# A change to a kernel

A Trainium2 kernel in Tile for eight cores. Each change is traced through the code before it is run; then its result is given, and at the end why.

## The inputs

From the reference program:

~~~python
kernel_name = 'mk_seq_preln_d1_jaxref_r8_404764'
~~~

The reference program's inputs, by name, type and shape, before any split over the cores:

~~~text
L0_attn_hidden_states: bfloat16 [2, 2048, 128]
L0_attn_rel_pos: bfloat16 [1]
L0_attn_Wq: bfloat16 [128, 128]
L0_attn_Wk: bfloat16 [128, 128]
L0_attn_Wv: bfloat16 [128, 128]
L0_attn_Wo: bfloat16 [128, 128]
L0_ffn_Wg: bfloat16 [128, 8]
L0_ffn_W1: bfloat16 [8, 128, 256]
L0_ffn_W2: bfloat16 [8, 256, 128]
~~~

## The kernel

This version passes the check below.

~~~python
import numpy as np
import ml_dtypes
import concourse.bass as bass
from concourse import mybir
from concourse.masks import make_identity
N_HEADS = 8
SEG = 512
NT = 4
EPS = 1e-5
A = mybir.AluOpType
F = mybir.ActivationFunctionType
AX = mybir.AxisListType
BF = mybir.dt.bfloat16
FP = mybir.dt.float32
def input_shard_spec():
    return {"L0_attn_hidden_states": ("core_a", ("core_b", "hbm"), None)}
def _tables():
    gamma = 1.0 - np.exp2(-5.0 - np.arange(N_HEADS, dtype=np.float64))
    i = np.arange(64)
    diff = i[None, :] - i[:, None]
    amask = np.zeros((2, 64, 4, 64))
    for g in range(4):
        for par in range(2):
            amask[par, :, g, :] = np.where(diff >= 0, 0.25 * gamma[2 * g + par] ** np.maximum(diff, 0), 0.0)
    gh = np.repeat(gamma, 16)
    t = np.arange(SEG)
    kdec = gh[None, None, :] ** (-(128 * np.arange(NT)[None, :, None] + np.arange(128)[:, None, None] + 1.0))
    qdec = 0.25 * gh[:, None] ** (t[None, :] + 1.0)
    par_row = (np.arange(128) // 16) % 2
    smask = (par_row[:, None] == (np.arange(32) // 16)[None, :]).astype(np.float64)
    head = np.arange(128) // 16
    bmask = (head[:, None] == head[None, :]).astype(np.float64)
    kt_ = np.concatenate([kdec.reshape(128, -1), smask], axis=1)
    qt_ = np.concatenate([qdec, amask.reshape(128, -1), bmask], axis=1)
    coef = np.zeros((8, 128, 8, 128))
    for p in range(8):
        for r in range(8):
            if r // 4 == p // 4 and r < p:
                coef[p, np.arange(128), r, np.arange(128)] = gh ** (SEG * (p - r))
    return [a.astype(ml_dtypes.bfloat16) for a in (kt_, qt_, coef.reshape(8, 128, 1024))]
def kernel(tc, ins, outs):
    nc = tc.nc
    E = mybir.EngineType
    with tc.sbuf_pool(name="sb", bufs=1) as sb, tc.psum_pool(name="ps", bufs=2) as ps, tc.manual_schedule(
            engines={E.PE, E.DVE, E.Activation, E.Pool, E.SP}):
        allst = sb.tile([128, 8, 32], BF, name="allst")
        ev = [sb.tile([128, 8, 256], BF, name=f"ev{h}") for h in range(2)]
        with tc.collective(replica_groups=[list(range(8))], shared_outs=[allst[:], ev[0][:], ev[1][:]], sems=3) as cc:
            _body(tc, nc, ins, outs[0], sb, ps, cc, allst, ev)
def _body(tc, nc, ins, out, sb, ps, cc, allst, ev):
    x = ins["L0_attn_hidden_states"]
    kt_np, qt_np, ct_np = _tables()
    ktab = nc.inline_tensor(kt_np)
    qtab = nc.inline_tensor(qt_np)
    ctab = nc.inline_tensor(ct_np)
    V, S, G, T = nc.vector, nc.scalar, nc.gpsimd, nc.tensor
    if True:
        def bank(tag, dt=FP):
            return ps.tile([128, 512], dt, name="bank" + tag, tag=tag, bufs=4 if tag == "A" else 2)
        xb = sb.tile([128, NT, 128], BF, name="xb")
        nc.sync.dma_start(out=xb[:], in_=x[0].rearrange("(n p) d -> p n d", p=128))
        wr = sb.tile([128, 3, 128], BF, name="wr")
        nc.sync.dma_start(out=wr[:, 0, :], in_=ins["L0_attn_Wk"][:, :])
        nc.sync.dma_start(out=wr[:, 1, :], in_=ins["L0_attn_Wv"][:, :])
        kta = sb.tile([128, 544], BF, name="kta")
        nc.sync.dma_start(out=kta[:], in_=ktab[:, :])
        kdec = kta[:, 0:512]
        smask = kta[:, 512:544]
        nc.sync.dma_start(out=wr[:, 2, :], in_=ins["L0_attn_Wq"][:, :])
        qta = sb.tile([128, 896], BF, name="qta")
        nc.sync.dma_start(out=qta[:], in_=qtab[:, :])
        qdec = qta[:, 0:512]
        amask = qta[:, 512:768].rearrange("p (g c) -> p g c", g=4)
        bmask = qta[:, 768:896]
        wo = sb.tile([128, 128], BF, name="wo")
        nc.sync.dma_start(out=wo[:], in_=ins["L0_attn_Wo"][:, :])
        pid = nc.sync.partition_id()
        diag = sb.tile([128, 8, 128], BF, name="diag")
        nc.sync.dma_start(out=diag[:].rearrange("p r m -> p (r m)"),
                          in_=ctab[bass.ds(pid, 1), :, :].rearrange("o p r -> p (o r)"))
        wg = sb.tile([128, 8], BF, name="wg")
        nc.sync.dma_start(out=wg[:], in_=ins["L0_ffn_Wg"][:, :])
        w1 = sb.tile([128, 8, 128, 2], BF, name="w1")
        w2 = sb.tile([128, 8, 2, 128], BF, name="w2")
        w1f = w1[:].rearrange("p e q k -> p e (q k)")
        w2f = w2[:].rearrange("p e k d -> p e (k d)")
        w1d = ins["L0_ffn_W1"].rearrange("e d h -> d e h")
        w2d = ins["L0_ffn_W2"].rearrange("e (p k) d -> p e (k d)", k=2)
        def load(dst, src, q):
            nc.sync.dma_start(out=dst[:, 2 * q:2 * q + 2, :], in_=src[:, 2 * q:2 * q + 2, :])
        for q in range(4):
            load(w1f, w1d, q)
            load(w2f, w2d, q)
        S.preload_act_table_set("natural_log_exp_and_others")
        idb = sb.tile([128, 128], BF, name="idb")
        make_identity(nc, idb[:])
        ones = sb.tile([128, 1], BF, name="ones")
        G.memset(ones[:], 1.0 / 128)
        epsc = sb.tile([128, 1], FP, name="epsc")
        G.memset(epsc[:], EPS)
        vd = sb.tile([128, 8, 128], BF, name="vd")
        V.memset(vd[:], 0.0)
        cmat = sb.tile([128, 128], BF, name="cmat")
        V.tensor_scalar(cmat[:], idb[:], -1.0 / 128, None, op0=A.add)
        st = sb.tile([128, NT, 6], FP, name="st")
        mv = sb.tile([128, NT, 2], FP, name="mv")
        lnv = sb.tile([128, NT], FP, name="lnv")
        rs1 = sb.tile([128, NT], FP, name="rs1")
        xn = sb.tile([128, NT, 128], BF, name="xn")
        xr = sb.tile([128, 512], BF, name="xr")
        xt = sb.tile([128, 512], BF, name="xt")
        xrp = bank("B", BF)
        for n in range(NT):
            T.transpose(xrp[:, n * 128:(n + 1) * 128], xb[:, n, :], idb[:])
        for h in range(2):
            hs = slice(2 * h, 2 * h + 2)
            for n in (2 * h, 2 * h + 1):
                V.bn_stats(st[:, n, :], xb[:, n, :])
            for n in (2 * h, 2 * h + 1):
                V.bn_aggr(mv[:, n, :], st[:, n, :])
            S.activation(lnv[:, hs], mv[:, hs, 1], F.Ln, bias=epsc[:])
            S.activation(rs1[:, hs], lnv[:, hs], F.Exp, scale=-0.5)
        for h in range(2):
            b = bank("A", BF)
            for k in range(2):
                n = 2 * h + k
                V.tensor_scalar(xn[:, n, :], xb[:, n, :], mv[:, n, 0:1], rs1[:, n:n + 1], op0=A.subtract, op1=A.mult)
                T.transpose(b[:, k * 128:(k + 1) * 128], xn[:, n, :], idb[:])
            S.copy(xt[:, 256 * h:256 * h + 256], b[:, 0:256])
        pmask = sb.tile([128, 2], FP, name="pmask")
        G.tensor_copy(pmask[:], smask[:, 0:32:16])
        kd = sb.tile([128, NT, 128], BF, name="kd")
        vn = sb.tile([128, NT, 128], BF, name="vn")
        kb = bank("C")
        vb = bank("C")
        for n in range(NT):
            ns = slice(n * 128, n * 128 + 128)
            T.matmul(kb[:, ns], xt[:, ns], wr[:, 0, :], start=True, stop=True)
            T.matmul(vb[:, ns], xt[:, ns], wr[:, 1, :], start=True, stop=True)
        V.tensor_tensor(kd[:].rearrange("p n d -> p (n d)"), kb[:], kdec, op=A.mult)
        S.copy(vn[:].rearrange("p n d -> p (n d)"), vb[:])
        ktb = bank("A")
        T.matmul(ktb[:], wr[:, 0, :], xt[:], start=True, stop=True)
        kt2 = sb.tile([128, 8, 2, 64], BF, name="kt2")
        S.activation(kt2[:, :, 0, :], ktb[:].rearrange("p (c j) -> p c j", c=8), F.Copy, scale=pmask[:, 0:1])
        V.tensor_scalar(kt2[:, :, 1, :], ktb[:].rearrange("p (c j) -> p c j", c=8), pmask[:, 1:2], None, op0=A.mult)
        cgs = [slice(32 * g, 32 * g + 32) for g in range(4)]
        qtb = bank("A")
        s4 = bank("A")
        for n in range(NT):
            for g in range(4):
                T.matmul(s4[cgs[g], 0:32], kd[:, n, cgs[g]], vn[:, n, cgs[g]], start=(n == 0), stop=(n == NT - 1),
                         tile_position=(0, 32 * g))
        lst = sb.tile([128, 32], BF, name="lst")
        V.tensor_tensor(lst[:], s4[:, 0:32], smask, op=A.mult)
        inc0 = cc.remote_dma_broadcast_einops(allst[:], lst[:], remote_sem=cc.sems[0], repeat="R p f -> S p R f")
        cc.wait_inc(cc.sems[0], inc0, acquire=[allst[:]])
        T.matmul(qtb[:], wr[:, 2, :], xt[:], start=True, stop=True)
        q = sb.tile([128, 512], BF, name="q")
        S.copy(q[:], qtb[:])
        qd = sb.tile([128, 512], BF, name="qd")
        G.tensor_tensor(qd[:], q[:], qdec, op=A.mult)
        vdb = bank("B")
        for c in range(8):
            for par in range(2):
                T.matmul(vdb[64 * par:64 * par + 64, c * 64:c * 64 + 64], xt[:, c * 64:c * 64 + 64],
                         wr[:, 1, :].rearrange("p (g r e) -> p g r e", g=4, r=2)[:, :, par, :], start=True, stop=True,
                         tile_position=(0, 64 * par))
        for par in range(2):
            rows = slice(64 * par, 64 * par + 64)
            S.copy(vd[rows].rearrange("p c (g r e) -> p (c g) r e", g=4, r=2)[:, :, par, :],
                   vdb[rows, :].rearrange("p (c e) -> p c e", e=16))
        ab = [bank("A") for _ in range(4)]
        att = sb.tile([128, 4, 8, 64], BF, name="att")
        for g in range(4):
            for c in range(8):
                T.matmul(ab[g][:, c * 64:c * 64 + 64], kt2[cgs[g], c, :, :].rearrange("p a j -> p (a j)"),
                         q[cgs[g], c * 64:c * 64 + 64], start=True, stop=True, tile_position=(32 * g, 0))
        tb = bank("C")
        hb_ = bank("C")
        for n in range(3):
            T.matmul(tb[:, n * 128:n * 128 + 128], kd[:, n, :], vn[:, n, :], start=True, stop=True)
        for n in range(NT):
            T.matmul(hb_[:, n * 128:n * 128 + 128], kd[0:64, n, :], vn[0:64, n, :], start=True, stop=True)
        def mask_att(g):
            m = amask[:, g, :].unsqueeze(1).to_broadcast([128, 8, 64])
            if g == 3:
                raw = sb.tile([128, 8, 64], BF, name="raw")
                S.copy(raw[:].rearrange("p c i -> p (c i)"), ab[g][:])
                G.tensor_tensor(att[:, g], raw[:], m, op=A.mult)
            else:
                V.tensor_tensor(att[:, g], ab[g][:].rearrange("p (c i) -> p c i", c=8), m, op=A.mult)
        mask_att(0)
        mask_att(1)
        mask_att(3)
        mask_att(2)
        ssb = sb.tile([128, 7, 128], BF, name="ssb")
        V.tensor_tensor(ssb[:, 0:3, :], tb[:, 0:384].rearrange("p (m c) -> p m c", m=3),
                        bmask.unsqueeze(1).to_broadcast([128, 3, 128]), op=A.mult)
        V.tensor_tensor(ssb[:, 3:7, :], hb_[:].rearrange("p (m c) -> p m c", m=4),
                        bmask.unsqueeze(1).to_broadcast([128, 4, 128]), op=A.mult)
        S.copy(xr[:], xrp[:, 0:512])
        ob = bank("B")
        for g in range(4):
            for c in range(8):
                T.matmul(ob[cgs[g], c * 64:c * 64 + 64], vd[:, c, cgs[g]], att[:, g, c, :], start=(c == 0), stop=False,
                         tile_position=(0, 32 * g))
        for n in range(3):
            T.matmul(ob[:, 128 * n + 128:512], ssb[:, n, :], qd[:, 128 * n + 128:512], start=False, stop=False)
        for n in range(NT):
            hs = slice(n * 128 + 64, n * 128 + 128)
            T.matmul(ob[:, hs], ssb[:, 3 + n, :], qd[:, hs], start=False, stop=False)
        sip = bank("B")
        for r in range(8):
            T.matmul(sip[:, 0:32], diag[:, r, :], allst[:, r, :], start=(r == 0), stop=(r == 7))
        sin = sb.tile([128, 4, 32], BF, name="sin")
        V.tensor_tensor(sin[:], sip[:, 0:32].unsqueeze(1).to_broadcast([128, 4, 32]),
                        bmask.rearrange("p (g c) -> p g c", g=4), op=A.mult)
        T.matmul(ob[:], sin[:].rearrange("p g c -> p (g c)"), qd[:], start=False, stop=True)
        o = sb.tile([128, 512], BF, name="o")
        S.copy(o[:, 0:256], ob[:, 0:256])
        V.tensor_copy(o[:, 256:512], ob[:, 256:512])
        wsum = sb.tile([128, 1], FP, name="wsum")
        V.tensor_reduce(wsum[:], wo[:], axis=AX.X, op=A.add)
        wob = sb.tile([128, 1], BF, name="wob")
        V.tensor_scalar(wob[:], wsum[:], -1.0 / 128, None, op0=A.mult)
        x2b = sb.tile([128, 2, 256], BF, name="x2b")
        x2l = sb.tile([128, 2, 256], BF, name="x2l")
        x2q = sb.tile([128, 2, 256], BF, name="x2q")
        for h in range(2):
            hs = slice(256 * h, 256 * h + 256)
            b = bank("A")
            T.matmul(b[:, 0:256], cmat[:], xr[:, hs], start=True, stop=False)
            T.matmul(b[:, 0:256], wo[:], o[:, hs], start=False, stop=False)
            T.matmul(b[:, 0:256], wob[:, 0:1].to_broadcast([128, 128]), o[:, hs], start=False, stop=True)
            S.copy(x2b[:, h, :], b[:, 0:256])
            V.scalar_tensor_tensor(x2l[:, h, :], b[:, 0:256], 1.0, x2b[:, h, :], op0=A.mult, op1=A.subtract)
            G.tensor_tensor(x2q[:, h, :], x2b[:, h, :], x2b[:, h, :], op=A.mult)
        ops = [bank("C"), bank("C")]
        cw = sb.tile([128, 2, 8, 2], FP, name="cw")
        def gate():
            gb = bank("B")
            for n in range(NT):
                h, k = n // 2, n % 2
                c = slice(k * 128, k * 128 + 128)
                T.matmul(gb[:, n * 8:n * 8 + 8], x2b[:, h, c], wg[:], start=True, stop=False)
                T.matmul(gb[:, n * 8:n * 8 + 8], x2l[:, h, c], wg[:], start=False, stop=True)
            for n in range(NT):
                h, k = n // 2, n % 2
                c = slice(k * 128, k * 128 + 128)
                T.matmul(gb[:, 32 + n:33 + n], x2q[:, h, c], ones[:], start=True, stop=True)
            t4 = [128, NT]
            t48 = [128, NT, 8]
            def tl(shape, name):
                return sb.tile(shape, FP, name=name)
            l2, g2, r22 = [tl(t4, "g" + str(i)) for i in range(3)]
            S.activation(l2[:], gb[:, 32:36], F.Ln, bias=epsc[:])
            S.activation(g2[:], l2[:], F.Exp, scale=-0.5)
            S.activation(r22[:], l2[:], F.Exp, scale=-1.0)
            z, mx, zs, ex, sel, pm = [tl(t48, "h" + str(i)) for i in range(6)]
            V.tensor_tensor(z[:], gb[:, 0:32].rearrange("p (n e) -> p n e", e=8),
                            g2[:].unsqueeze(2).to_broadcast(t48), op=A.mult)
            for n in range(NT):
                V.max(mx[:, n, :], z[:, n, :])
            V.tensor_tensor(zs[:], z[:], mx[:, :, 0:1].to_broadcast(t48), op=A.subtract)
            S.activation(ex[:], zs[:], F.Exp)
            V.tensor_tensor(sel[:], z[:], mx[:, :, 1:2].to_broadcast(t48), op=A.is_ge)
            V.tensor_tensor(pm[:], ex[:], sel[:], op=A.mult)
            ssum, tsum, den, rd, rr = [tl(t4, "i" + str(i)) for i in range(5)]
            V.tensor_reduce(ssum[:], ex[:], axis=AX.X, op=A.add)
            V.tensor_reduce(tsum[:], pm[:], axis=AX.X, op=A.add)
            V.scalar_tensor_tensor(den[:], ssum[:], 1e-8, tsum[:], op0=A.mult, op1=A.add)
            V.reciprocal(rd[:], den[:])
            V.tensor_tensor(rr[:], rd[:], r22[:], op=A.mult)
            V.tensor_tensor(cw[:].rearrange("p h e k -> p h k e"),
                            pm[:].rearrange("p (h k) e -> p h k e", h=2),
                            rr[:].rearrange("p (h k) -> p h k", h=2).unsqueeze(3).to_broadcast([128, 2, 2, 8]), op=A.mult)
        steps = [(h, e) for h in range(2) for e in range(8)]
        rsq = {}
        ybs = {}
        ycs = {}
        def s_w1(s):
            h, e = steps[s]
            hb = bank("A")
            for k in range(2):
                T.matmul(hb[:, k * 256:k * 256 + 256], w1[:, e, :, k], x2b[:, h, :], start=True, stop=True)
            r = sb.tile([128, 512], BF, name="r", tag="r", bufs=4)
            S.activation(r[:], hb[:], F.Relu)
            rsq[s] = r
        def s_sq(s):
            r2 = sb.tile([128, 512], BF, name="r2", tag="r2", bufs=4)
            eng = G if s % 16 in POOL_SQ else V
            eng.tensor_tensor(r2[:], rsq[s][:], rsq[s][:], op=A.mult)
            rsq[s] = r2
        def s_w2(s):
            h, e = steps[s]
            if e % 2 == 0:
                ybs[s // 2] = bank("B")
            yb = ybs[s // 2]
            for k in range(2):
                c0 = ((e % 2) * 2 + k) * 128
                for hh in range(2):
                    T.matmul(yb[:, c0:c0 + 128], rsq[s][:, hh * 256 + k * 128:hh * 256 + k * 128 + 128], w2[:, e, hh, :],
                             start=(hh == 0), stop=(hh == 1))
            if e % 2 == 1:
                yc = sb.tile([128, 4, 128], BF, name="yc", tag="yc", bufs=2)
                V.tensor_tensor(yc[:], yb[:].rearrange("p (a d) -> p a d", a=4),
                                cw[:, h, e - 1:e + 1, :].rearrange("p e k -> p (e k)").unsqueeze(2).to_broadcast([128, 4, 128]), op=A.mult)
                ycs[s // 2] = yc
        def s_sum(p):
            h, ep = p // 4, p % 4
            for de in range(2):
                T.matmul(ops[h][:, 0:256], idb[:], ycs[p][:, 2 * de:2 * de + 2, :].rearrange("p a d -> p (a d)"),
                         start=False, stop=(ep == 3 and de == 1))
        def s_attn(h):
            for k in range(2):
                n = 2 * h + k
                T.matmul(ops[h][:, k * 128:k * 128 + 128], o[:, n * 128:n * 128 + 128], wo[:], start=(k == 0), stop=False)
        def s_fin(h):
            fin = sb.tile([128, 2, 128], BF, name=f"fin{h}")
            V.tensor_tensor(fin[:], ops[h][:, 0:256].rearrange("p (k d) -> p k d", k=2), xb[:, 2 * h:2 * h + 2, :], op=A.add)
            inc = cc.remote_dma_broadcast_einops(ev[h][:], fin[:].rearrange("p a d -> p (a d)"), remote_sem=cc.sems[1 + h],
                                                 repeat="R p f -> S p R f")
            cc.wait_inc(cc.sems[1 + h], inc, acquire=[ev[h][:]])
            od = out.rearrange("b (s h n p) d -> h b s p n d", s=4, h=2, n=2, p=128)
            for b in range(2):
                for s in range(4):
                    nc.sync.dma_start(out=od[h, b, s], in_=ev[h][:, b * 4 + s, :].rearrange("p (n d) -> p n d", n=2))
        POOL_SQ = (0, 1, 4, 7, 10, 12)
        L1, L2, L3 = 1, 3, 5
        for t in range(16 + L3 + 1):
            if t < 16:
                s_w1(t)
            if t == 1:
                gate()
                s_attn(0)
                s_attn(1)
            if 0 <= t - L1 < 16:
                s_sq(t - L1)
            if 0 <= t - L2 < 16:
                s_w2(t - L2)
            if 0 <= t - L3 < 16 and (t - L3) % 2 == 1:
                s_sum((t - L3) // 2)
                if (t - L3) % 8 == 7:
                    s_fin((t - L3) // 8)
~~~

## The check

Each version is built for the chip and then run in the instruction-level simulator with its race detector on. The run must end, and the outputs must be finite and agree with the reference within bounds. A version can fail by a data race, a semaphore race, a deadlock, NaN or inf, wrong values, a read of memory that it has not written, or a refusal by the build. The simulator fills memory that was never written with NaN and refuses most reads of bytes that still belong to an earlier tile. Tile gives a tile its slot at its first write; tiles of one tag take their slots in the order in which the code first writes them, while other ready work may be reordered; a deadlock over slots is found when the kernel is built.

## Change 1, to the kernel above

~~~diff
--- before.py
+++ after.py
@@ -28,10 +28,8 @@
     qdec = 0.25 * gh[:, None] ** (t[None, :] + 1.0)
     par_row = (np.arange(128) // 16) % 2
     smask = (par_row[:, None] == (np.arange(32) // 16)[None, :]).astype(np.float64)
-    head = np.arange(128) // 16
-    bmask = (head[:, None] == head[None, :]).astype(np.float64)
     kt_ = np.concatenate([kdec.reshape(128, -1), smask], axis=1)
-    qt_ = np.concatenate([qdec, amask.reshape(128, -1), bmask], axis=1)
+    qt_ = np.concatenate([qdec, amask.reshape(128, -1)], axis=1)
     coef = np.zeros((8, 128, 8, 128))
     for p in range(8):
         for r in range(8):
@@ -67,30 +65,27 @@
         kdec = kta[:, 0:512]
         smask = kta[:, 512:544]
         nc.sync.dma_start(out=wr[:, 2, :], in_=ins["L0_attn_Wq"][:, :])
-        qta = sb.tile([128, 896], BF, name="qta")
+        qta = sb.tile([128, 768], BF, name="qta")
         nc.sync.dma_start(out=qta[:], in_=qtab[:, :])
         qdec = qta[:, 0:512]
         amask = qta[:, 512:768].rearrange("p (g c) -> p g c", g=4)
-        bmask = qta[:, 768:896]
         wo = sb.tile([128, 128], BF, name="wo")
         nc.sync.dma_start(out=wo[:], in_=ins["L0_attn_Wo"][:, :])
+        w1 = sb.tile([128, 8, 128, 2], BF, name="w1")
+        w2 = sb.tile([128, 8, 2, 128], BF, name="w2")
+        nc.sync.dma_start(out=w1[:].rearrange("p e q k -> p e (q k)"), in_=ins["L0_ffn_W1"].rearrange("e d h -> d e h"))
+        w2f = w2[:].rearrange("p e k d -> p e (k d)")
+        w2d = ins["L0_ffn_W2"].rearrange("e (p k) d -> p e (k d)", k=2)
+        for z in range(2):
+            nc.sync.dma_start(out=w2f[:, 4 * z:4 * z + 4, :], in_=w2d[:, 4 * z:4 * z + 4, :])
+        wg = sb.tile([128, 8], BF, name="wg")
+        nc.sync.dma_start(out=wg[:], in_=ins["L0_ffn_Wg"][:, :])
         pid = nc.sync.partition_id()
         diag = sb.tile([128, 8, 128], BF, name="diag")
         nc.sync.dma_start(out=diag[:].rearrange("p r m -> p (r m)"),
                           in_=ctab[bass.ds(pid, 1), :, :].rearrange("o p r -> p (o r)"))
-        wg = sb.tile([128, 8], BF, name="wg")
-        nc.sync.dma_start(out=wg[:], in_=ins["L0_ffn_Wg"][:, :])
-        w1 = sb.tile([128, 8, 128, 2], BF, name="w1")
-        w2 = sb.tile([128, 8, 2, 128], BF, name="w2")
-        w1f = w1[:].rearrange("p e q k -> p e (q k)")
-        w2f = w2[:].rearrange("p e k d -> p e (k d)")
-        w1d = ins["L0_ffn_W1"].rearrange("e d h -> d e h")
-        w2d = ins["L0_ffn_W2"].rearrange("e (p k) d -> p e (k d)", k=2)
-        def load(dst, src, q):
-            nc.sync.dma_start(out=dst[:, 2 * q:2 * q + 2, :], in_=src[:, 2 * q:2 * q + 2, :])
-        for q in range(4):
-            load(w1f, w1d, q)
-            load(w2f, w2d, q)
+        xp = sb.tile([128, 2, 256], BF, name="xp")
+        nc.sync.dma_start(out=xp[:], in_=x[0].rearrange("(h p k) d -> p h (k d)", h=2, k=2))
         S.preload_act_table_set("natural_log_exp_and_others")
         idb = sb.tile([128, 128], BF, name="idb")
         make_identity(nc, idb[:])
@@ -100,18 +95,22 @@
         G.memset(epsc[:], EPS)
         vd = sb.tile([128, 8, 128], BF, name="vd")
         V.memset(vd[:], 0.0)
-        cmat = sb.tile([128, 128], BF, name="cmat")
-        V.tensor_scalar(cmat[:], idb[:], -1.0 / 128, None, op0=A.add)
+        wke = sb.tile([128, 2, 128], BF, name="wke")
+        G.memset(wke[:], 0.0)
+        wbk = bank("B")
+        def warm(n, cols=512):
+            for _ in range(n):
+                T.matmul(wbk[:, 0:cols], vd[:, 0, :], vd[:].rearrange("p c e -> p (c e)")[:, 0:cols], start=True, stop=True)
+        warm(9)
         st = sb.tile([128, NT, 6], FP, name="st")
         mv = sb.tile([128, NT, 2], FP, name="mv")
         lnv = sb.tile([128, NT], FP, name="lnv")
         rs1 = sb.tile([128, NT], FP, name="rs1")
         xn = sb.tile([128, NT, 128], BF, name="xn")
-        xr = sb.tile([128, 512], BF, name="xr")
         xt = sb.tile([128, 512], BF, name="xt")
-        xrp = bank("B", BF)
-        for n in range(NT):
-            T.transpose(xrp[:, n * 128:(n + 1) * 128], xb[:, n, :], idb[:])
+        for par in range(2):
+            G.tensor_copy(wke[:, par, :].rearrange("p (g r e) -> p g r e", g=4, r=2)[:, :, par, :],
+                          wr[:, 0, :].rearrange("p (g r e) -> p g r e", g=4, r=2)[:, :, par, :])
         for h in range(2):
             hs = slice(2 * h, 2 * h + 2)
             for n in (2 * h, 2 * h + 1):
@@ -127,8 +126,16 @@
                 V.tensor_scalar(xn[:, n, :], xb[:, n, :], mv[:, n, 0:1], rs1[:, n:n + 1], op0=A.subtract, op1=A.mult)
                 T.transpose(b[:, k * 128:(k + 1) * 128], xn[:, n, :], idb[:])
             S.copy(xt[:, 256 * h:256 * h + 256], b[:, 0:256])
-        pmask = sb.tile([128, 2], FP, name="pmask")
-        G.tensor_copy(pmask[:], smask[:, 0:32:16])
+        nm = sb.tile([128, NT], FP, name="nm")
+        nmh = sb.tile([128, NT], BF, name="nmh")
+        nml = sb.tile([128, NT], BF, name="nml")
+        G.tensor_scalar(nm[:], mv[:, :, 0], -1.0, None, op0=A.mult)
+        G.tensor_copy(nmh[:], nm[:])
+        G.tensor_tensor(nml[:], nm[:], nmh[:], op=A.subtract)
+        wsum = sb.tile([128, 1], FP, name="wsum")
+        V.tensor_reduce(wsum[:], wo[:], axis=AX.X, op=A.add)
+        wob = sb.tile([128, 1], BF, name="wob")
+        V.tensor_scalar(wob[:], wsum[:], -1.0 / 128, None, op0=A.mult)
         kd = sb.tile([128, NT, 128], BF, name="kd")
         vn = sb.tile([128, NT, 128], BF, name="vn")
         kb = bank("C")
@@ -139,13 +146,18 @@
             T.matmul(vb[:, ns], xt[:, ns], wr[:, 1, :], start=True, stop=True)
         V.tensor_tensor(kd[:].rearrange("p n d -> p (n d)"), kb[:], kdec, op=A.mult)
         S.copy(vn[:].rearrange("p n d -> p (n d)"), vb[:])
-        ktb = bank("A")
-        T.matmul(ktb[:], wr[:, 0, :], xt[:], start=True, stop=True)
         kt2 = sb.tile([128, 8, 2, 64], BF, name="kt2")
-        S.activation(kt2[:, :, 0, :], ktb[:].rearrange("p (c j) -> p c j", c=8), F.Copy, scale=pmask[:, 0:1])
-        V.tensor_scalar(kt2[:, :, 1, :], ktb[:].rearrange("p (c j) -> p c j", c=8), pmask[:, 1:2], None, op0=A.mult)
+        ktb = []
+        for par in range(2):
+            ktb.append(bank("A"))
+            T.matmul(ktb[par][:], wke[:, par, :], xt[:], start=True, stop=True)
+        V.tensor_copy(kt2[:, :, 1, :], ktb[1][:].rearrange("p (c j) -> p c j", c=8))
+        S.copy(kt2[:, :, 0, :], ktb[0][:].rearrange("p (c j) -> p c j", c=8))
         cgs = [slice(32 * g, 32 * g + 32) for g in range(4)]
         qtb = bank("A")
+        T.matmul(qtb[:], wr[:, 2, :], xt[:], start=True, stop=True)
+        q = sb.tile([128, 512], BF, name="q")
+        S.copy(q[:], qtb[:])
         s4 = bank("A")
         for n in range(NT):
             for g in range(4):
@@ -155,126 +167,120 @@
         V.tensor_tensor(lst[:], s4[:, 0:32], smask, op=A.mult)
         inc0 = cc.remote_dma_broadcast_einops(allst[:], lst[:], remote_sem=cc.sems[0], repeat="R p f -> S p R f")
         cc.wait_inc(cc.sems[0], inc0, acquire=[allst[:]])
-        T.matmul(qtb[:], wr[:, 2, :], xt[:], start=True, stop=True)
-        q = sb.tile([128, 512], BF, name="q")
-        S.copy(q[:], qtb[:])
+        for par in range(2):
+            for cp in range(2):
+                rows = slice(64 * par, 64 * par + 64)
+                src = slice(64 * cp, 64 * cp + 64)
+                G.tensor_copy(vd[rows].rearrange("p (n c) (g r e) -> p n c g r e", c=2, g=4, r=2)[:, :, cp, :, par, :],
+                              vn[src].rearrange("p n (g r e) -> p n g r e", g=4, r=2)[:, :, :, par, :])
         qd = sb.tile([128, 512], BF, name="qd")
         G.tensor_tensor(qd[:], q[:], qdec, op=A.mult)
-        vdb = bank("B")
-        for c in range(8):
-            for par in range(2):
-                T.matmul(vdb[64 * par:64 * par + 64, c * 64:c * 64 + 64], xt[:, c * 64:c * 64 + 64],
-                         wr[:, 1, :].rearrange("p (g r e) -> p g r e", g=4, r=2)[:, :, par, :], start=True, stop=True,
-                         tile_position=(0, 64 * par))
-        for par in range(2):
-            rows = slice(64 * par, 64 * par + 64)
-            S.copy(vd[rows].rearrange("p c (g r e) -> p (c g) r e", g=4, r=2)[:, :, par, :],
-                   vdb[rows, :].rearrange("p (c e) -> p c e", e=16))
+        tb = bank("C")
+        for n in range(3):
+            for g in range(4):
+                T.matmul(tb[cgs[g], n * 32:n * 32 + 32], kd[:, n, cgs[g]], vn[:, n, cgs[g]], start=True, stop=True,
+                         tile_position=(0, 32 * g))
+        for n in range(NT):
+            for g in range(4):
+                T.matmul(tb[cgs[g], 96 + n * 32:128 + n * 32], kd[0:64, n, cgs[g]], vn[0:64, n, cgs[g]], start=True,
+                         stop=True, tile_position=(0, 32 * g))
+        ssb = sb.tile([128, 7, 32], BF, name="ssb")
+        V.tensor_tensor(ssb[:], tb[:, 0:224].rearrange("p (m c) -> p m c", m=7),
+                        smask.unsqueeze(1).to_broadcast([128, 7, 32]), op=A.mult)
         ab = [bank("A") for _ in range(4)]
         att = sb.tile([128, 4, 8, 64], BF, name="att")
         for g in range(4):
             for c in range(8):
                 T.matmul(ab[g][:, c * 64:c * 64 + 64], kt2[cgs[g], c, :, :].rearrange("p a j -> p (a j)"),
                          q[cgs[g], c * 64:c * 64 + 64], start=True, stop=True, tile_position=(32 * g, 0))
-        tb = bank("C")
-        hb_ = bank("C")
-        for n in range(3):
-            T.matmul(tb[:, n * 128:n * 128 + 128], kd[:, n, :], vn[:, n, :], start=True, stop=True)
-        for n in range(NT):
-            T.matmul(hb_[:, n * 128:n * 128 + 128], kd[0:64, n, :], vn[0:64, n, :], start=True, stop=True)
-        def mask_att(g):
-            m = amask[:, g, :].unsqueeze(1).to_broadcast([128, 8, 64])
-            if g == 3:
-                raw = sb.tile([128, 8, 64], BF, name="raw")
-                S.copy(raw[:].rearrange("p c i -> p (c i)"), ab[g][:])
-                G.tensor_tensor(att[:, g], raw[:], m, op=A.mult)
-            else:
-                V.tensor_tensor(att[:, g], ab[g][:].rearrange("p (c i) -> p c i", c=8), m, op=A.mult)
-        mask_att(0)
-        mask_att(1)
-        mask_att(3)
-        mask_att(2)
-        ssb = sb.tile([128, 7, 128], BF, name="ssb")
-        V.tensor_tensor(ssb[:, 0:3, :], tb[:, 0:384].rearrange("p (m c) -> p m c", m=3),
-                        bmask.unsqueeze(1).to_broadcast([128, 3, 128]), op=A.mult)
-        V.tensor_tensor(ssb[:, 3:7, :], hb_[:].rearrange("p (m c) -> p m c", m=4),
-                        bmask.unsqueeze(1).to_broadcast([128, 4, 128]), op=A.mult)
-        S.copy(xr[:], xrp[:, 0:512])
+        raw = sb.tile([128, 2, 8, 64], BF, name="raw")
+        am = [amask[:, g, :].unsqueeze(1).to_broadcast([128, 8, 64]) for g in range(4)]
+        for g in range(2):
+            V.tensor_tensor(att[:, g], ab[g][:].rearrange("p (c i) -> p c i", c=8), am[g], op=A.mult)
+            S.copy(raw[:, g].rearrange("p c i -> p (c i)"), ab[2 + g][:])
+        for g in range(2, 4):
+            V.tensor_tensor(att[:, g], raw[:, g - 2], am[g], op=A.mult)
+        x2p = [bank("A"), bank("A")]
+        for n in range(NT):
+            dst = x2p[n // 2][:, (n % 2) * 128:(n % 2) * 128 + 128]
+            T.matmul(dst, xb[:, n, :], idb[:], start=(n % 2 == 0), stop=False)
+            T.matmul(dst, nmh[:, n:n + 1].to_broadcast([128, 128]), idb[:], start=False, stop=False)
+            T.matmul(dst, nml[:, n:n + 1].to_broadcast([128, 128]), idb[:], start=False, stop=False)
         ob = bank("B")
         for g in range(4):
             for c in range(8):
                 T.matmul(ob[cgs[g], c * 64:c * 64 + 64], vd[:, c, cgs[g]], att[:, g, c, :], start=(c == 0), stop=False,
                          tile_position=(0, 32 * g))
+        def inter(w, lo, hi, last=False):
+            for g in range(4):
+                T.matmul(ob[cgs[g], lo:hi], w[cgs[g], :], qd[cgs[g], lo:hi], start=False, stop=last,
+                         tile_position=(32 * g, 32 * g))
         for n in range(3):
-            T.matmul(ob[:, 128 * n + 128:512], ssb[:, n, :], qd[:, 128 * n + 128:512], start=False, stop=False)
-        for n in range(NT):
-            hs = slice(n * 128 + 64, n * 128 + 128)
-            T.matmul(ob[:, hs], ssb[:, 3 + n, :], qd[:, hs], start=False, stop=False)
+            inter(ssb[:, n, :], 128 * n + 128, 512)
+        for n in range(NT):
+            inter(ssb[:, 3 + n, :], n * 128 + 64, n * 128 + 128)
         sip = bank("B")
         for r in range(8):
             T.matmul(sip[:, 0:32], diag[:, r, :], allst[:, r, :], start=(r == 0), stop=(r == 7))
-        sin = sb.tile([128, 4, 32], BF, name="sin")
-        V.tensor_tensor(sin[:], sip[:, 0:32].unsqueeze(1).to_broadcast([128, 4, 32]),
-                        bmask.rearrange("p (g c) -> p g c", g=4), op=A.mult)
-        T.matmul(ob[:], sin[:].rearrange("p g c -> p (g c)"), qd[:], start=False, stop=True)
+        sin = sb.tile([128, 32], BF, name="sin")
+        V.tensor_copy(sin[:], sip[:, 0:32])
+        inter(sin[:], 0, 512, True)
         o = sb.tile([128, 512], BF, name="o")
         S.copy(o[:, 0:256], ob[:, 0:256])
-        V.tensor_copy(o[:, 256:512], ob[:, 256:512])
-        wsum = sb.tile([128, 1], FP, name="wsum")
-        V.tensor_reduce(wsum[:], wo[:], axis=AX.X, op=A.add)
-        wob = sb.tile([128, 1], BF, name="wob")
-        V.tensor_scalar(wob[:], wsum[:], -1.0 / 128, None, op0=A.mult)
+        S.copy(o[:, 256:512], ob[:, 256:512])
         x2b = sb.tile([128, 2, 256], BF, name="x2b")
         x2l = sb.tile([128, 2, 256], BF, name="x2l")
         x2q = sb.tile([128, 2, 256], BF, name="x2q")
         for h in range(2):
             hs = slice(256 * h, 256 * h + 256)
-            b = bank("A")
-            T.matmul(b[:, 0:256], cmat[:], xr[:, hs], start=True, stop=False)
+            b = x2p[h]
             T.matmul(b[:, 0:256], wo[:], o[:, hs], start=False, stop=False)
             T.matmul(b[:, 0:256], wob[:, 0:1].to_broadcast([128, 128]), o[:, hs], start=False, stop=True)
             S.copy(x2b[:, h, :], b[:, 0:256])
+            V.tensor_tensor(x2q[:, h, :], x2b[:, h, :], x2b[:, h, :], op=A.mult)
             V.scalar_tensor_tensor(x2l[:, h, :], b[:, 0:256], 1.0, x2b[:, h, :], op0=A.mult, op1=A.subtract)
-            G.tensor_tensor(x2q[:, h, :], x2b[:, h, :], x2b[:, h, :], op=A.mult)
         ops = [bank("C"), bank("C")]
         cw = sb.tile([128, 2, 8, 2], FP, name="cw")
+        t4 = [128, NT]
+        t48 = [128, NT, 8]
+        def tl(shape, name):
+            return sb.tile(shape, FP, name=name)
+        l2, g2, r22 = [tl(t4, "g" + str(i)) for i in range(3)]
+        zc, zs, mx, ex, sel, pm = [tl(t48, "h" + str(i)) for i in range(6)]
+        ssum, tsum, den, rd, rr = [tl(t4, "i" + str(i)) for i in range(5)]
         def gate():
             gb = bank("B")
             for n in range(NT):
                 h, k = n // 2, n % 2
-                c = slice(k * 128, k * 128 + 128)
-                T.matmul(gb[:, n * 8:n * 8 + 8], x2b[:, h, c], wg[:], start=True, stop=False)
-                T.matmul(gb[:, n * 8:n * 8 + 8], x2l[:, h, c], wg[:], start=False, stop=True)
+                T.matmul(gb[:, 32 + n:33 + n], x2q[:, h, k:256:2], ones[:], start=True, stop=True)
             for n in range(NT):
                 h, k = n // 2, n % 2
-                c = slice(k * 128, k * 128 + 128)
-                T.matmul(gb[:, 32 + n:33 + n], x2q[:, h, c], ones[:], start=True, stop=True)
-            t4 = [128, NT]
-            t48 = [128, NT, 8]
-            def tl(shape, name):
-                return sb.tile(shape, FP, name=name)
-            l2, g2, r22 = [tl(t4, "g" + str(i)) for i in range(3)]
+                T.matmul(gb[:, n * 8:n * 8 + 8], x2b[:, h, k:256:2], wg[:], start=True, stop=False)
+                T.matmul(gb[:, n * 8:n * 8 + 8], x2l[:, h, k:256:2], wg[:], start=False, stop=True)
+            lg = gb[:, 0:32].rearrange("p (n e) -> p n e", e=8)
             S.activation(l2[:], gb[:, 32:36], F.Ln, bias=epsc[:])
             S.activation(g2[:], l2[:], F.Exp, scale=-0.5)
             S.activation(r22[:], l2[:], F.Exp, scale=-1.0)
-            z, mx, zs, ex, sel, pm = [tl(t48, "h" + str(i)) for i in range(6)]
-            V.tensor_tensor(z[:], gb[:, 0:32].rearrange("p (n e) -> p n e", e=8),
-                            g2[:].unsqueeze(2).to_broadcast(t48), op=A.mult)
             for n in range(NT):
-                V.max(mx[:, n, :], z[:, n, :])
-            V.tensor_tensor(zs[:], z[:], mx[:, :, 0:1].to_broadcast(t48), op=A.subtract)
+                V.max(mx[:, n, :], lg[:, n, :])
+            V.tensor_tensor(zc[:], lg, mx[:, :, 0:1].to_broadcast(t48), op=A.subtract)
+            V.tensor_tensor(sel[:], lg, mx[:, :, 1:2].to_broadcast(t48), op=A.is_ge)
+            V.tensor_tensor(zs[:], zc[:], g2[:].unsqueeze(2).to_broadcast(t48), op=A.mult)
+            yield
             S.activation(ex[:], zs[:], F.Exp)
-            V.tensor_tensor(sel[:], z[:], mx[:, :, 1:2].to_broadcast(t48), op=A.is_ge)
+            yield
+            V.tensor_reduce(ssum[:], ex[:], axis=AX.X, op=A.add)
             V.tensor_tensor(pm[:], ex[:], sel[:], op=A.mult)
-            ssum, tsum, den, rd, rr = [tl(t4, "i" + str(i)) for i in range(5)]
-            V.tensor_reduce(ssum[:], ex[:], axis=AX.X, op=A.add)
             V.tensor_reduce(tsum[:], pm[:], axis=AX.X, op=A.add)
+            yield
             V.scalar_tensor_tensor(den[:], ssum[:], 1e-8, tsum[:], op0=A.mult, op1=A.add)
             V.reciprocal(rd[:], den[:])
             V.tensor_tensor(rr[:], rd[:], r22[:], op=A.mult)
+            yield
             V.tensor_tensor(cw[:].rearrange("p h e k -> p h k e"),
                             pm[:].rearrange("p (h k) e -> p h k e", h=2),
                             rr[:].rearrange("p (h k) -> p h k", h=2).unsqueeze(3).to_broadcast([128, 2, 2, 8]), op=A.mult)
+            yield
         steps = [(h, e) for h in range(2) for e in range(8)]
         rsq = {}
         ybs = {}
@@ -300,7 +306,7 @@
             for k in range(2):
                 c0 = ((e % 2) * 2 + k) * 128
                 for hh in range(2):
-                    T.matmul(yb[:, c0:c0 + 128], rsq[s][:, hh * 256 + k * 128:hh * 256 + k * 128 + 128], w2[:, e, hh, :],
+                    T.matmul(yb[:, c0:c0 + 128], rsq[s][:, hh * 256 + k:hh * 256 + 256:2], w2[:, e, hh, :],
                              start=(hh == 0), stop=(hh == 1))
             if e % 2 == 1:
                 yc = sb.tile([128, 4, 128], BF, name="yc", tag="yc", bufs=2)
@@ -315,28 +321,30 @@
         def s_attn(h):
             for k in range(2):
                 n = 2 * h + k
-                T.matmul(ops[h][:, k * 128:k * 128 + 128], o[:, n * 128:n * 128 + 128], wo[:], start=(k == 0), stop=False)
+                T.matmul(ops[h][:, k * 128:k * 128 + 128], o[:, h * 256 + k:h * 256 + 256:2], wo[:], start=(k == 0), stop=False)
         def s_fin(h):
-            fin = sb.tile([128, 2, 128], BF, name=f"fin{h}")
-            V.tensor_tensor(fin[:], ops[h][:, 0:256].rearrange("p (k d) -> p k d", k=2), xb[:, 2 * h:2 * h + 2, :], op=A.add)
-            inc = cc.remote_dma_broadcast_einops(ev[h][:], fin[:].rearrange("p a d -> p (a d)"), remote_sem=cc.sems[1 + h],
+            fin = sb.tile([128, 256], BF, name=f"fin{h}")
+            V.tensor_tensor(fin[:], ops[h][:, 0:256], xp[:, h, :], op=A.add)
+            inc = cc.remote_dma_broadcast_einops(ev[h][:], fin[:], remote_sem=cc.sems[1 + h],
                                                  repeat="R p f -> S p R f")
             cc.wait_inc(cc.sems[1 + h], inc, acquire=[ev[h][:]])
-            od = out.rearrange("b (s h n p) d -> h b s p n d", s=4, h=2, n=2, p=128)
-            for b in range(2):
-                for s in range(4):
-                    nc.sync.dma_start(out=od[h, b, s], in_=ev[h][:, b * 4 + s, :].rearrange("p (n d) -> p n d", n=2))
-        POOL_SQ = (0, 1, 4, 7, 10, 12)
+            od = out.rearrange("b (s h p k) d -> h p (b s) (k d)", s=4, h=2, k=2)
+            for z in range(2):
+                nc.sync.dma_start(out=od[h, :, 4 * z:4 * z + 4, :], in_=ev[h][:, 4 * z:4 * z + 4, :])
+        POOL_SQ = (0, 3, 6, 9, 12)
+        gt = gate()
         L1, L2, L3 = 1, 3, 5
         for t in range(16 + L3 + 1):
             if t < 16:
                 s_w1(t)
             if t == 1:
-                gate()
+                next(gt)
                 s_attn(0)
                 s_attn(1)
             if 0 <= t - L1 < 16:
                 s_sq(t - L1)
+            if 2 <= t <= 5:
+                next(gt)
             if 0 <= t - L2 < 16:
                 s_w2(t - L2)
             if 0 <= t - L3 < 16 and (t - L3) % 2 == 1:
~~~

### Trace

1. The diff, hunk by hunk.
 - Tables: `bmask` leaves `qt_`, and `qta` shrinks from 896 to 768 columns.
 - Loads: W1 in one DMA, W2 in two; `wg` and `diag` reordered; new `xp` [128,2,256].
 - `cmat`, `xr` and `xrp` go. `wke`, `wbk` (tag B) and `warm(9)` arrive.
 - `pmask` goes; `nm`, `nmh`, `nml` arrive on GpSimd; `wsum` and `wob` move up.
 - `ktb` becomes two tag A banks; the `q` work moves before `s4`.
 - `vd` is now copied from `vn` on GpSimd; `vdb` goes.
 - `tb` is one tag C bank, `ssb` is [128,7,32], and `raw` holds two groups.
 - `x2p`: two tag A banks. `inter` uses tiles (32g,32g). `sin` is [128,32].
 - `gate` becomes a generator with yields, fed by `next(gt)` at t = 1 and t = 2..5.
 - Token order inside a half changes to (p k); `od` and `POOL_SQ` change.

2. Tables. `qdec` has 512 columns and `amask` 2·64·4·64/128 = 256, together 768, which matches `qta` and the slice `512:768`. Every use of `bmask` is replaced in the printed hunks. Closed.

3. Loads and token order. `xp` holds token 256h+2p+k at partition p. The consumers use `x2b[:, h, k:256:2]`, `rsq[s][:, hh * 256 + k:hh * 256 + 256:2]` and `o[:, h * 256 + k:h * 256 + 256:2]`, so column j of a step-2 slice is token 256h+2j+k. The residual and the output `"b (s h p k) d -> h p (b s) (k d)"` use the same order. The groups b and s merge, since four s blocks of 512 tokens fill one b block of 2048. The slot of sender b*4+s agrees with `ev[h][:, 4 * z:4 * z + 4, :]`. Closed.

4. Warm-up. `warm` reads `vd` after `V.memset(vd[:], 0.0)`, and 512 columns of fp32 fill exactly one bank. `wbk` is never read, so it retains no consumer that blocks its slot. Tag B is then first written as `wbk`, `ob`, `sip`, `gb`, `ybs[0]`, and so on. `sip` reuses `wbk`'s slot, and `gb`, first written after both `o` copies, reuses `sip`'s. No circular wait appears there.

5. K split. `G.memset(wke[:], 0.0)` covers both parities, then GpSimd copies the columns of each parity from `wr[:, 0, :]`. Thus `ktb[par]` has zero rows for the other parity, as the former `pmask` scaling gave. Both `ktb` banks are full 512-column matmuls with start=True. Closed.

6. Is the `vd` copy right across partitions? Destination rows 64par+j, chunk 2n+cp, receive `vn` rows 64cp+j of tile n. The token is 128n+64cp+j, which is chunk 2n+cp, row j. The view is [64,4,4,16] on both sides. Both operands are SBUF, so the Trainium skill's ban on GpSimd in PSUM is not met. The uncopied head columns keep the memset zero. Tile orders the copy after `warm`'s reads of `vd`. Closed.

7. Tag A. First writes: b0, b1, ktb0, ktb1, qtb, s4, ab0..ab3, x2p0, x2p1, hb of step 0, and so on. With four slots, x2p0 and x2p1 each need one of ab0..ab3 released, by a VectorE product into `att` or by `S.copy(raw...)`. Those reads need only `ab`, `amask` and earlier work, not the later `ob` matmuls, so PE may wait there. hb of step 0 comes after all of those reads. Step 2 waits for `x2p[0]`'s readers, all before the loop. No cycle.

8. `x2p` accumulation. n=0 starts the bank; n=1 writes columns 128..255 with start=False. Those has_written bits were cleared by n=0, so the first write overwrites, per the Trainium skill's PSUM page (a first_mm matmul clears the whole bank's bits on its quadrants). `xb` against `idb` gives the transpose, and `nmh`+`nml` give minus the mean in two bf16 parts. The later `wo` and `wob` products add on. Values hold.

9. Tiled intra-state matmuls. Could `inter` collide in `ob`? Tiles (32g,32g) sit on different row tiles but write different quadrants. The measured collision on the PSUM page needs one bank × quadrant, so successive g differ. Preceding `ob` matmuls use K=128 and occupy all row groups. Within a quadrant the row tile of successive `inter` calls is the same. `tb` has three blocks to column 96 and four more to column 224, matching `tb[:, 0:224]` and `ssb`'s seven. Each diagonal 32 block masked by `smask` is the per-head state, so dropping `bmask` keeps the values. `sin` needs no mask: `lst` was masked with `smask` before broadcast and `diag` is diagonal.

10. Gate, part one. Call at t=1 runs through `V.tensor_tensor(zs[:], ...)`, then the first yield. `lg` is the only PSUM input of each VectorE instruction. Scaling after the subtraction leaves the order of logits unchanged, since `g2` is positive. Fine so far.

11. Gate, remaining parts. By hand:
 - t=2: second `next`, `S.activation(ex[:], zs[:], F.Exp)`.
 - t=3: third `next`, `ssum`, `pm`, `tsum`. Then `s_w2(0)`: e=0, matmuls only.
 - t=4: fourth `next`, `den`, `rd`, `rr`, and a yield. Then `s_w2(1)`.
 - t=5: fifth `next`, `V.tensor_tensor(cw[:]...`, and the last yield.
 There are five yields for five calls, so no StopIteration occurs.

12. Who has written `cw` when `s_w2(1)` is issued at t=4? `L1, L2, L3 = 1, 3, 5` stands unchanged, so t−L2 = 1, giving (h,e) = (0,1). The branch `if e % 2 == 1` issues on VectorE a product of `yb` with `cw[:, h, e - 1:e + 1, :]`, that is `cw[:, 0, 0:2, :]`.

13. The only writer of `cw` is the fifth segment, first reached at t=5. Its tile is made by `sb.tile([128, 2, 8, 2], FP, name="cw")` with no memset. Within t=5, `next(gt)` precedes `s_w2(2)`, but pair 0 was already issued one trip earlier. Could the order be reversed by dependence tracking? A read traced before the write gives at most a write-after-read edge, which holds the write later still; both are on VectorE in written order. In the unchanged kernel the whole of `gate()` ran at t=1, before the read. The suspicion stands.

14. Later pairs: `s_w2(3)` at t=6 reads `cw` after t=5, and t=19, the last `s_sum`-feeding range, is well past it. Only pair 0 is hit, on all eight cores. It would feed `yc` and `ops[0]`, then `fin0`.

15. Weighing. The read of `cw` at t=4 before its first write at t=5 is certain on every schedule. Since Tile gives a slot at the first write, the tile has not even a place when read; NaN in the outputs would be only the consequence. Nothing found in steps 2 to 10 fails earlier. The forecast is a read of unwritten memory.

Verdict before the run: it reads memory that it has not written, or goes out of bounds (chance of passing: 3 in 100).

### Result

The version read memory that it had not written, or went out of bounds.

~~~text
concourse.bass_interp.WorkerFailure: Worker process crashed during simulation: 1 (exit code 1), 2 (exit code 1), 3 (exit code 1), 4 (exit code 1), 5 (exit code 1), 6 (exit code 1), 7 (exit code 1), 8 (exit code 1)
Worker 1 raised RuntimeError: Attempt to read data for sbuf tensor cw_437 (id: 49) accessed memory that's uninitialized
(The other workers' errors are in this exception's `raised`, and on stderr.)
~~~

## Trying a fix

Steps 12 and 13 found it: the message's `cw_437` is the tile `cw`, read by `s_w2(1)` at t=4 while its writer waits for t=5. The repair must write `cw` by t=4; joining the last two segments does so and keeps the staged gate.

~~~diff
--- before.py
+++ after.py
@@ -277,5 +277,4 @@
             V.reciprocal(rd[:], den[:])
             V.tensor_tensor(rr[:], rd[:], r22[:], op=A.mult)
-            yield
             V.tensor_tensor(cw[:].rearrange("p h e k -> p h k e"),
                             pm[:].rearrange("p (h k) e -> p h k e", h=2),
@@ -344,5 +343,5 @@
             if 0 <= t - L1 < 16:
                 s_sq(t - L1)
-            if 2 <= t <= 5:
+            if 2 <= t <= 4:
                 next(gt)
             if 0 <= t - L2 < 16:
~~~

The generator now has four yields and four calls, at t = 1, 2, 3 and 4, so no StopIteration arises. The call at t=4 writes `cw` before `s_w2(1)` in the same trip, and later pairs read it afterwards. `pm`, `rd` and `r22` are ready earlier in program order. The remaining risk is a second fault in the large rewrite that the early stop hid, such as a race or wrong values in the tiled matmuls. Chance of passing: 88 in 100.

The patched version passed the check.

The run confirms that `cw` now has its values before `s_w2(1)` reads them, and that nothing in the rest of the rewrite fails the check; the patched version was not run on a chip. This is a cure: the write itself moves to t = 4. It gives up one pause, since the reciprocal chain and the `cw` product now share a trip. The write did not have to come by t = 4, as the try has it: by the code, raising L2 to 4 would put `s_w2(1)` at t = 5, after the write of that trip. That variant was not run.

## Why change 1 failed

A tile's values must be written earlier in the program than any instruction that reads them: a read traced first gets no edge from a later write, and Tile does not move the write in front of it. The rule comes from program order in the code together with the message. Before the change `gate()` ran whole at t = 1. By the code a chip would be harmed too: the pair's product would use stale SBUF bytes as gate weights. No chip run shows it.

The trace in hindsight. The forecast was right, and the cause too: steps 11 to 13 decided it.

Step 14 is false in "t=19, the last `s_sum`-feeding range": `s_w2(15)` falls at t = 18, since `0 <= t - L2 < 16` with L2 = 3; at t = 19 no `s_w2` runs. Its finding, that only pair 0 is hit, stands, since pair 1 is read at t = 6.

Step 15's remark that the tile "has not even a place when read" is not borne out: the build passed, and the message reports a read of uninitialized memory in an sbuf tensor. The forecast does not rest on that remark.

To carry over. When a helper is cut into a generator advanced once per loop trip, compare the trip, and the place within the trip, of the write that gives a tile its values with those of the first read of them.
